# A change to a kernel

A Trainium2 kernel in Tile for eight cores. Each change is traced through the code before it is run; then its result is given, and at the end why.

## The kernel

This version passes the check below.

~~~python
import math
import concourse.bass as bass
from concourse import mybir
from concourse.libnrt import (
    PhysicalAddress,
    get_dma_mask_from_physical,
    logical_to_physical_core_id,
)
BF = mybir.dt.bfloat16
F32 = mybir.dt.float32
ALU = mybir.AluOpType
ACT = mybir.ActivationFunctionType
AX = mybir.AxisListType
ENG = mybir.EngineType
NB = 4
NWARM = 8
C = 128
L = 1024
KC = 8
EPS = 1e-5
def input_shard_spec():
    eight = ("core_a", "core_b", "hbm")
    return {"x": (eight, None, None), "ctx_4096": (eight, None, None)}
def kernel(tc, ins, outs):
    nc = tc.nc
    out = outs[0]
    x_d, y_d = ins["x"], ins["ctx_4096"]
    i0 = lambda n: ins["L0_xattn_" + n]
    i1 = lambda n: ins["L1_xattn_" + n]
    col = lambda ap: ap[:].unsqueeze(1)
    from contextlib import ExitStack
    with ExitStack() as es:
        cst = es.enter_context(tc.tile_pool(name="cst", bufs=1))
        wts = es.enter_context(tc.tile_pool(name="wts", bufs=1))
        big = es.enter_context(tc.tile_pool(name="big", bufs=1))
        wk2 = es.enter_context(tc.tile_pool(name="wk2", bufs=2))
        rcv = es.enter_context(tc.tile_pool(name="rcv", bufs=1))
        drm = es.enter_context(tc.tile_pool(name="drm", bufs=1, space=bass.MemoryType.DRAM))
        psS = es.enter_context(tc.tile_pool(name="psS", bufs=2, space=bass.MemoryType.PSUM))
        psP = es.enter_context(tc.tile_pool(name="psP", bufs=2, space=bass.MemoryType.PSUM))
        psM = es.enter_context(tc.tile_pool(name="psM", bufs=2, space=bass.MemoryType.PSUM))
        kp = lambda ap: ap[:, :].rearrange("(k p) n -> p k n", p=128)
        SC0 = 1.0 / math.sqrt(128.0)
        SC1 = 1.0 / math.sqrt(32.0)
        warm = cst.tile([128, 512], BF, name="warm")
        nc.vector.memset(warm[:], 0.0)
        wrm1 = cst.tile([128, 1], F32, name="wrm1")
        nc.scalar.activation(out=wrm1[:], in_=warm[:, 0:1], func=ACT.Exp)
        idb = cst.tile([128, 128], BF, name="idb")
        nc.gpsimd.memset(idb[:], 0.0)
        nc.gpsimd.affine_select(out=idb[:], in_=idb[:], compare_op=ALU.not_equal, fill=1.0,
                                base=0, pattern=[[-1, 128]], channel_multiplier=1)
        pw = psP.tile([128, 512], F32, name="pw", tag="p")
        for i in range(NWARM):
            nc.tensor.matmul(pw[:], lhsT=warm[:, 0:128], rhs=warm[:], start=True, stop=True)
        y = [big.tile([C, L], BF, name=f"y{b}") for b in range(NB)]
        x = [big.tile([C, L], BF, name=f"x{b}") for b in range(NB)]
        for b in range(NB):
            nc.sync.dma_start(out=y[b][:], in_=y_d[b, :, :])
        w0 = {}
        for n in ("Wk", "Wq", "Wo", "Wv"):
            w0[n] = cst.tile([C, C], BF, name="l0" + n)
            nc.scalar.dma_start(out=w0[n][:], in_=i0(n)[:, :])
        wk = wts.tile([128, KC, 256], BF, name="wk")
        wv = wts.tile([128, KC, 256], BF, name="wv")
        for b in range(NB):
            nc.sync.dma_start(out=x[b][:], in_=x_d[b, :, :])
        nc.sync.dma_start(out=wk[:], in_=kp(i1("Wk")))
        nc.sync.dma_start(out=wv[:], in_=kp(i1("Wv")))
        bk4 = cst.tile([4, C], BF, name="bk4")
        bq36 = cst.tile([36, C], BF, name="bq36")
        vb = cst.tile([C, 1], BF, name="vb")
        vbo = cst.tile([C, 1], BF, name="vbo")
        vgw = cst.tile([C, 1], BF, name="vgw")
        vgb = cst.tile([C, 1], BF, name="vgb")
        gwB = cst.tile([C, C], BF, name="gwB")
        nc.gpsimd.dma_start(out=bk4[:], in_=i0("bk")[:].unsqueeze(0).to_broadcast([4, C]))
        nc.gpsimd.dma_start(out=bq36[32:36, :], in_=i0("bq")[:].unsqueeze(0).to_broadcast([4, C]))
        msk = cst.tile([128, 8, 16], BF, name="msk")
        nc.gpsimd.memset(msk[:], 0.0)
        nc.gpsimd.affine_select(out=msk[:], in_=msk[:], compare_op=ALU.is_ge, fill=-1e30,
                                base=0, pattern=[[-16, 8], [0, 16]], channel_multiplier=1)
        nc.gpsimd.affine_select(out=msk[:], in_=msk[:], compare_op=ALU.is_ge, fill=-1e30,
                                base=15, pattern=[[16, 8], [0, 16]], channel_multiplier=-1)
        akv = cst.tile([128, KC, 32], BF, name="akv")
        aq = cst.tile([128, KC, 32], BF, name="aq")
        ao = cst.tile([128, KC, 32], BF, name="ao")
        bkv = cst.tile([128, 512], BF, name="bkv")
        bq = cst.tile([128, 1024], BF, name="bq")
        bo = cst.tile([128, 1024], BF, name="bo")
        yT = big.tile([128, KC, NB, 132], BF, name="yT")
        xT = big.tile([128, KC, NB, 132], BF, name="xT", tag="xT")
        S36 = cst.tile([128, 64], F32, name="S36")
        l36 = cst.tile([36, 128], F32, name="l36")
        r36 = cst.tile([36, NB, 128], F32, name="r36")
        Lc = cst.tile([1, 36], BF, name="Lc")
        nhalf = cst.tile([128, NB], F32, name="nhalf")
        onesN = cst.tile([128, 128], F32, name="onesN")
        negB = cst.tile([128, 128], BF, name="negB")
        sel = cst.tile([128, 8, 128], BF, name="sel")
        v = big.tile([128, NB, 8, 33], BF, name="v")
        nm = [cst.tile([128, 4, 32], BF, name=f"nm{i}") for i in range(2)]
        nc.vector.memset(yT[:, :, :, 128:129], 1.0)
        nc.vector.memset(bkv[0:32, :], 0.0)
        nc.vector.memset(S36[:], 0.0)
        nc.vector.memset(l36[:], 0.0)
        nc.vector.memset(r36[:], 0.0)
        nc.vector.memset(Lc[:], float(L))
        nc.vector.memset(xT[:, :, :, 128:129], 1.0)
        nc.vector.memset(onesN[:], 1.0 / (C * L))
        nc.vector.memset(negB[:], -1.0)
        nc.vector.memset(nhalf[:], -0.5)
        nc.vector.memset(aq[:], 0.0)
        nc.vector.memset(bq[0:32, :], 0.0)
        nc.vector.memset(ao[:], 0.0)
        nc.vector.memset(bo[0:32, :], 0.0)
        nc.vector.memset(v[:, :, :, 32:33], 1.0)
        for i in range(2):
            nc.vector.memset(nm[i][:], 0.0)
        nc.gpsimd.dma_start(out=akv[:, :, 0:16], in_=kp(i1("Ak")))
        nc.gpsimd.dma_start(out=akv[:, :, 16:32], in_=kp(i1("Av")))
        nc.gpsimd.dma_start(out=bkv[0:16, 0:256], in_=i1("Bk")[:, :])
        nc.gpsimd.dma_start(out=bkv[16:32, 256:512], in_=i1("Bv")[:, :])
        nc.gpsimd.dma_start(out=vb[:], in_=col(i0("bv")))
        nc.gpsimd.dma_start(out=vbo[:], in_=col(i0("bo")))
        nc.gpsimd.dma_start(out=vgw[:], in_=col(i0("gn_w")))
        nc.gpsimd.dma_start(out=vgb[:], in_=col(i0("gn_b")))
        nc.gpsimd.dma_start(out=gwB[:], in_=i0("gn_w")[:].unsqueeze(0).to_broadcast([C, C]))
        nc.gpsimd.dma_start(out=aq[:, :, 0:16], in_=kp(i1("Aq")))
        nc.gpsimd.dma_start(out=bq[0:16, :], in_=i1("Bq")[:, :])
        nc.gpsimd.dma_start(out=ao[:, :, 0:16], in_=kp(i1("Ao")))
        nc.gpsimd.dma_start(out=bo[0:16, :], in_=i1("Bo")[:, :])
        wq = [wts.tile([128, 2, 1024], BF, name=f"wq{h}") for h in range(4)]
        wo = [wts.tile([128, 2, 1024], BF, name=f"wo{h}") for h in range(4)]
        ld = lambda t, n, h: nc.sync.dma_start(
            out=t[h][:], in_=i1(n)[256 * h : 256 * h + 256, :].rearrange("(k p) n -> p k n", p=128))
        for h in range(4):
            ld(wq, "Wq", h)
        wT = cst.tile([128, 3, 128], BF, name="wT")
        wqkf = cst.tile([128, 256], F32, name="wqkf")
        cg = cst.tile([128, NB], F32, name="cg")
        vgw32 = cst.tile([128, 1], F32, name="vgw32")
        vgb32 = cst.tile([128, 1], F32, name="vgb32")
        gbD = cst.tile([128, 128], BF, name="gbD")
        d4 = lambda p0: idb[p0 : p0 + 4, p0 : p0 + 4].unsqueeze(2).to_broadcast([4, 4, 128])
        def l0_weights():
            ptw = psM.tile([128, 3, 128], BF, name="ptw", tag="m")
            for i, n in enumerate(("Wq", "Wk", "Wo")):
                nc.tensor.transpose(ptw[:, i, :], w0[n][:], idb[:])
            nc.scalar.copy(out=wT[:], in_=ptw[:])
            nc.scalar.copy(out=wqkf[:], in_=ptw[:, 0:2, :])
            nc.vector.tensor_tensor(out=r36[0:4, :, :], in0=bk4[:].unsqueeze(1).to_broadcast([4, 4, 128]),
                                    in1=d4(0), op=ALU.mult)
            nc.vector.tensor_copy(out=l36[32:36, :], in_=bq36[32:36, :])
        def flip(src, dst, b):
            pt = psM.tile([128, KC, 128], BF, name="pt", tag="m")
            for k in range(KC):
                nc.tensor.transpose(pt[:, k, :], src[b][:, 128 * k : 128 * k + 128], idb[:])
            nc.vector.tensor_copy(out=dst[:, :, b, 0:128], in_=pt[:])
        def gram(src, pg, b):
            for k in range(KC):
                nc.tensor.matmul(pg[:, b // 2, 132 * (b % 2) : 132 * (b % 2) + 129], lhsT=src[:, k, b, 0:128],
                                 rhs=src[:, k, b, 0:129], start=(k == 0), stop=(k == KC - 1))
        def parts(pg):
            w = pg[:, :, 0:264].rearrange("p i (j n) -> p i j n", n=132)
            return w[:, :, :, 0:128], w[:, :, :, 128:129]
        four = lambda t: t[:].rearrange("p (i j) n -> p i j n", i=2)
        pg = psS.tile([128, 2, 512], F32, name="pg", tag="s")
        for b in range(NB):
            flip(y, yT, b)
            if b == 1:
                l0_weights()
            gram(yT, pg, b)
        pgG, pgS = parts(pg)
        nc.vector.tensor_copy(
            out=S36[:].rearrange("p (r c) -> p r c", c=32)[:, :, 0:4].rearrange("p r (i j) -> p r i j", i=2),
            in_=pgS.squeeze(3).unsqueeze(1).to_broadcast([128, 2, 2, 2]))
        g = cst.tile([128, NB, 128], BF, name="g")
        nc.scalar.copy(out=four(g), in_=pgG)
        pr = psM.tile([128, 256], F32, name="pr", tag="m")
        nc.tensor.matmul(pr[0:36, :], lhsT=S36[:, 0:36], rhs=wqkf[:], start=True, stop=False)
        nc.tensor.matmul(pr[0:36, 128:256], lhsT=Lc[:], rhs=bk4[0:1, :], start=False, stop=True)
        p1 = psM.tile([128, NB, 128], F32, name="p1", tag="m")
        for b in range(NB):
            nc.tensor.matmul(p1[:, b, :], lhsT=g[:, b, :], rhs=wT[:, 1, :], start=True, stop=True)
        nc.vector.scalar_tensor_tensor(out=r36[32:36, :, :], in0=pr[32:36, 128:256].unsqueeze(1).to_broadcast([4, 4, 128]),
                                       scalar=SC0, in1=d4(32), op0=ALU.mult, op1=ALU.mult)
        nc.vector.tensor_scalar(out=l36[0:4, :], in0=pr[0:4, 0:128], scalar1=SC0, scalar2=None, op0=ALU.mult)
        t1 = cst.tile([128, NB, 128], BF, name="t1")
        nc.scalar.mul(out=t1[:], in_=p1[:], mul=SC0)
        pgx = psS.tile([128, 2, 512], F32, name="pgx", tag="s")
        for b in range(NB):
            flip(x, xT, b)
            gram(xT, pgx, b)
        pxG, pxS = parts(pgx)
        gx = cst.tile([128, NB, 128], F32, name="gx")
        nc.scalar.copy(out=four(gx), in_=pxG)
        sx = cst.tile([128, NB], F32, name="sx")
        nc.vector.tensor_copy(out=sx[:].rearrange("p (i j) -> p i j", i=2), in_=pxS.squeeze(3))
        rep = lambda t: t.unsqueeze(1).to_broadcast([128, NB, 128])
        ps = psM.tile([128, NB, 128], F32, name="ps", tag="m")
        nc.tensor.matmul(ps[:], lhsT=idb[:], rhs=rep(msk[:].rearrange("p a b -> p (a b)")), start=True, stop=False)
        nc.tensor.matmul(ps[:], lhsT=l36[:], rhs=r36[:], start=False, stop=False)
        nc.tensor.matmul(ps[:], lhsT=wT[:, 0, :], rhs=t1[:], start=False, stop=True)
        nm0 = cst.tile([128, NB], F32, name="nmx")
        nc.vector.tensor_reduce(out=nm0[:], in_=ps[:], axis=AX.X, op=ALU.max, negate=True)
        a_e = cst.tile([128, NB, 128], F32, name="a_e")
        a_s = cst.tile([128, NB], F32, name="a_s")
        for b in range(NB):
            nc.scalar.activation(out=a_e[:, b, :], in_=ps[:, b, :], func=ACT.Exp, bias=nm0[:, b : b + 1],
                                 accum_out=a_s[:, b : b + 1])
        a_r = cst.tile([128, NB], F32, name="a_r")
        nc.vector.reciprocal(out=a_r[:], in_=a_s[:])
        a_n = cst.tile([128, NB, 128], BF, name="a_n")
        nc.vector.tensor_tensor(out=a_n[:], in0=a_e[:], in1=a_r[:].unsqueeze(2).to_broadcast([128, NB, 128]), op=ALU.mult)
        pb = psM.tile([128, NB, 128], F32, name="pb", tag="m")
        for b in range(NB):
            nc.tensor.matmul(pb[:, b, :], lhsT=a_n[:, b, :], rhs=wT[:, 2, :], start=True, stop=True)
        b1 = cst.tile([128, NB, 128], BF, name="b1")
        nc.scalar.copy(out=b1[:], in_=pb[:])
        pm = psM.tile([128, NB, 128], F32, name="pm", tag="m")
        nc.tensor.matmul(pm[:], lhsT=idb[:], rhs=rep(idb[:]), start=True, stop=False)
        nc.tensor.matmul(pm[:], lhsT=w0["Wv"][:], rhs=b1[:], start=False, stop=True)
        m32 = cst.tile([128, NB, 128], F32, name="m32")
        nc.scalar.copy(out=m32[:], in_=pm[:])
        pcv = psM.tile([128, NB], F32, name="pcv", tag="m")
        for b in range(NB):
            nc.tensor.matmul(pcv[:, b : b + 1], lhsT=b1[:, b, :], rhs=vb[:], start=True, stop=True)
        cv2 = cst.tile([128, NB], F32, name="cv2")
        nc.vector.tensor_tensor(out=cv2[:], in0=pcv[:], in1=vbo[:].to_broadcast([128, NB]), op=ALU.add)
        pu0 = psM.tile([128, NB], F32, name="pu0", tag="m")
        for b in range(NB):
            nc.tensor.matmul(pu0[:, b : b + 1], lhsT=m32[:, b, :], rhs=sx[:, b : b + 1], start=True, stop=True)
        pz = psM.tile([128, NB, 128], F32, name="pz", tag="m")
        for b in range(NB):
            nc.tensor.matmul(pz[:, b, :], lhsT=gx[:, b, :], rhs=m32[:, b, :], start=True, stop=True)
        st = cst.tile([128, 2, NB], F32, name="st")
        sc = cst.tile([128, 2, NB], F32, name="sc")
        wv2 = cst.tile([128, NB], F32, name="wv2")
        zj = cst.tile([128, NB, 128], BF, name="zj")
        nc.vector.tensor_scalar(out=sc[:, 0, :], in0=cv2[:], scalar1=float(L), scalar2=None, op0=ALU.mult)
        nc.vector.tensor_copy(out=st[:, 0, :], in_=pu0[:])
        nc.vector.scalar_tensor_tensor(out=wv2[:], in0=st[:, 0, :], scalar=2.0, in1=sc[:, 0, :], op0=ALU.mult, op1=ALU.add)
        nc.vector.tensor_tensor(out=sc[:, 1, :], in0=wv2[:], in1=cv2[:], op=ALU.mult)
        for b in range(NB):
            nc.vector.scalar_tensor_tensor(out=zj[:, b, :], in0=pz[:, b, :], scalar=1.0, in1=m32[:, b, :],
                                           op0=ALU.mult, op1=ALU.mult, accum_out=st[:, 1, b : b + 1])
        pn = psM.tile([128, 2, NB], F32, name="pn0", tag="m")
        nc.tensor.matmul(pn[:], lhsT=onesN[:], rhs=sc[:], start=True, stop=False)
        nc.tensor.matmul(pn[:], lhsT=onesN[:], rhs=st[:], start=False, stop=True)
        mv = cst.tile([128, 2, NB], F32, name="mv")
        nc.vector.tensor_copy(out=mv[:], in_=pn[:])
        m2 = cst.tile([128, NB], F32, name="m2")
        nc.vector.tensor_tensor(out=m2[:], in0=mv[:, 0, :], in1=mv[:, 0, :], op=ALU.mult)
        ve = cst.tile([128, NB], F32, name="ve")
        nc.vector.scalar_tensor_tensor(out=ve[:], in0=mv[:, 1, :], scalar=EPS, in1=m2[:], op0=ALU.add, op1=ALU.subtract)
        rs = cst.tile([128, NB], F32, name="rs")
        nc.gpsimd.tensor_tensor(out=rs[:], in0=ve[:], in1=nhalf[:], op=ALU.pow)
        mg = cst.tile([128, NB, 128], F32, name="mg")
        nc.vector.tensor_tensor(out=mg[:], in0=m32[:], in1=rep(gwB[:]), op=ALU.mult)
        nc.vector.tensor_copy(out=vgw32[:], in_=vgw[:])
        nc.vector.tensor_copy(out=vgb32[:], in_=vgb[:])
        nc.vector.tensor_tensor(out=cg[:], in0=cv2[:], in1=vgw[:].to_broadcast([128, NB]), op=ALU.mult)
        nc.vector.tensor_scalar(out=gbD[:], in0=idb[:], scalar1=vgb32[:], scalar2=None, op0=ALU.mult)
        tt = cst.tile([128, NB], F32, name="tt")
        nc.vector.scalar_tensor_tensor(out=tt[:], in0=mv[:, 0, :], scalar=vgw32[:], in1=cg[:], op0=ALU.mult, op1=ALU.subtract)
        dr = cst.tile([128, NB], F32, name="dr")
        nc.vector.tensor_tensor(out=dr[:], in0=tt[:], in1=rs[:], op=ALU.mult)
        wp = cst.tile([128, NB, 128], BF, name="wp")
        dg = cst.tile([128, NB, 128], BF, name="dg")
        for b in range(NB):
            if b < 2:
                nc.vector.tensor_scalar(out=wp[:, b, :], in0=mg[:, b, :], scalar1=rs[:, b : b + 1], scalar2=None, op0=ALU.mult)
            else:
                nc.scalar.activation(out=wp[:, b, :], in_=mg[:, b, :], func=ACT.Identity, scale=rs[:, b : b + 1])
            nc.vector.scalar_tensor_tensor(out=dg[:, b, :], in0=idb[:], scalar=dr[:, b : b + 1], in1=gbD[:],
                                           op0=ALU.mult, op1=ALU.subtract)
        gbc = cst.tile([128, NB], F32, name="gbc")
        nc.vector.tensor_tensor(out=gbc[:], in0=vgb32[:].to_broadcast([128, NB]), in1=dr[:], op=ALU.subtract)
        x1T = big.tile([128, KC, NB, 128], BF, name="x1T", tag="xT")
        for b in range(NB):
            for h in range(2):
                po = (psP, psM)[h].tile([128, 4, 128], F32, name=f"po{h}", tag="pm"[h])
                for k in range(4):
                    kk = 4 * h + k
                    nc.tensor.matmul(po[:, k, :], lhsT=x[b][:, 128 * kk : 128 * kk + 128], rhs=wp[:, b, :],
                                     start=(k == 0), stop=False)
                nc.tensor.matmul(po[:], lhsT=negB[:], rhs=rep(dg[:, b, :]), start=False, stop=True)
                (nc.scalar.copy, nc.vector.tensor_copy)[h](out=x1T[:, 4 * h : 4 * h + 4, b, :], in_=po[:])
        for s in range(1, 4):
            nc.vector.tensor_copy(out=bkv[32 * s : 32 * s + 32, :], in_=bkv[0:32, :])
        kTr = big.tile([128, 2, NB * C], BF, name="kTr")
        kT = big.tile([128, 8, NB * C], BF, name="kT")
        kd = drm.tile([128, 2, NB * C], BF, name="kd")
        pu = psP.tile([128, 512], F32, name="pu", tag="p")
        for k in range(KC):
            s = k % 4
            nc.tensor.matmul(pu[32 * s : 32 * s + 32, :], lhsT=akv[:, k, :], rhs=yT[:, k, :, 0:128],
                             start=(k < 4), stop=(k >= 4))
        ukv = cst.tile([128, 512], BF, name="ukv")
        nc.scalar.mul(out=ukv[:], in_=pu[:], mul=2.0)
        for hh in range(2):
            pk = psP.tile([128, 512], F32, name="pk", tag="p")
            for k in range(KC):
                nc.tensor.matmul(pk[:], lhsT=wk[:, k, 128 * hh : 128 * hh + 128], rhs=yT[:, k, :, 0:128],
                                 start=(k == 0), stop=False)
            nc.tensor.matmul(pk[:], lhsT=bkv[:, 128 * hh : 128 * hh + 128], rhs=ukv[:], start=False, stop=True)
            nc.scalar.copy(out=kTr[:, hh, :], in_=pk[:])
            nc.sync.dma_start(out=kd[:, hh, :], in_=kTr[:, hh, :])
            for s in range(4):
                nc.sync.dma_start(out=kT[32 * s : 32 * s + 32, 4 * hh : 4 * hh + 4, :],
                                  in_=kd[:, hh, :].rearrange("(g d) t -> d g t", d=32))
        for h in range(4):
            ld(wo, "Wo", h)
        for b in range(NB):
            pv = psP.tile([128, 512], F32, name="pv", tag="p")
            for k in range(KC):
                nc.tensor.matmul(pv[:, 0:256], lhsT=yT[:, k, b, 0:128], rhs=wv[:, k, :],
                                 start=(k == 0), stop=False)
            nc.tensor.matmul(pv[:, 0:256], lhsT=ukv[:, 128 * b : 128 * b + 128], rhs=bkv[:, 256:512],
                             start=False, stop=True)
            nc.vector.tensor_copy(out=v[:, b, :, 0:32], in_=pv[:, 0:256].rearrange("p (g d) -> p g d", g=8))
        for s in range(4):
            if s:
                nc.gpsimd.tensor_copy(out=bq[32 * s : 32 * s + 32, :], in_=bq[0:32, :])
            nc.gpsimd.tensor_copy(
                out=sel[32 * s : 32 * s + 32, :, :],
                in_=idb[32 * s : 32 * s + 32, 32 * s : 32 * s + 8].unsqueeze(2).to_broadcast([32, 8, 128]),
            )
        for s in range(1, 4):
            nc.gpsimd.tensor_copy(out=bo[32 * s : 32 * s + 32, :], in_=bo[0:32, :])
        qT = [[wk2.tile([128, 4, 2 * C], BF, name=f"qT{hh}") for hh in range(2)] for _ in range(2)]
        def q_proj(pr_):
            xs = lambda k: x1T[:, k, 2 * pr_ : 2 * pr_ + 2, :]
            pu = psP.tile([128, 512], F32, name="puq", tag="p")
            for k in range(KC):
                s = k % 4
                nc.tensor.matmul(pu[32 * s : 32 * s + 32, 0:256], lhsT=aq[:, k, :], rhs=xs(k),
                                 start=(k < 4), stop=(k >= 4))
            uq = wk2.tile([128, 256], BF, name="uq")
            nc.scalar.mul(out=uq[:], in_=pu[:, 0:256], mul=2.0)
            for hh in range(2):
                for j in range(4):
                    ns = slice(128 * (4 * hh + j), 128 * (4 * hh + j) + 128)
                    pq = psP.tile([128, 512], F32, name="pq", tag="p")
                    for k in range(KC):
                        nc.tensor.matmul(pq[:, 0:256], lhsT=wq[k // 2][:, k % 2, ns], rhs=xs(k),
                                         start=(k == 0), stop=False)
                    nc.tensor.matmul(pq[:, 0:256], lhsT=bq[:, ns], rhs=uq[:], start=False, stop=True)
                    nc.scalar.copy(out=qT[pr_][hh][:, j, :], in_=pq[:, 0:256])
        recv = [rcv.tile([128, 7, w], BF, name=f"recv{i}") for i, w in enumerate((1024, 1024, 1024, 512, 512))]
        ob = [big.tile([128, 1024], BF, name=f"ob{b}") for b in range(NB)]
        ctxT = {}
        nmTs, cxs = {}, {}
        def nat(b, hh, half):
            pr_, bo_ = b // 2, 128 * (b % 2)
            ts = slice(128 * b, 128 * b + 128)
            pn = psS.tile([128, 2, 4, 128], F32, name="pn", tag="s")
            for j in range(4):
                for s in range(2):
                    pp = slice(32 * (2 * half + s), 32 * (2 * half + s) + 32)
                    nc.tensor.matmul(pn[:, s, j, :], lhsT=qT[pr_][hh][pp, j, bo_ : bo_ + 128],
                                     rhs=kT[pp, 4 * hh + j, ts], start=True, stop=True)
            nc.vector.tensor_reduce(out=nm[b % 2][:, 2 * half : 2 * half + 2, 4 * hh : 4 * hh + 4], in_=pn[:],
                                    axis=AX.X, op=ALU.max, negate=True)
        def nat_end(b):
            pt = psM.tile([128, 128], BF, name="pnt", tag="m")
            nc.tensor.transpose(pt[:], nm[b % 2][:].rearrange("p a b -> p (a b)"), idb[:])
            nmTs[b] = wk2.tile([128, 128], BF, name="nmT")
            nc.vector.tensor_copy(out=nmTs[b][:], in_=pt[:])
            cxs[b] = wk2.tile([128, 8, 4, 32], BF, name="cx")
        def sct(b, hh, half):
            pr_, bo_ = b // 2, 128 * (b % 2)
            ts = slice(128 * b, 128 * b + 128)
            pst = psS.tile([128, 2, 4, 128], F32, name="pst", tag="s")
            for j in range(4):
                for s in range(2):
                    pp = slice(32 * (2 * half + s), 32 * (2 * half + s) + 32)
                    nc.tensor.matmul(pst[:, s, j, :], lhsT=kT[pp, 4 * hh + j, ts],
                                     rhs=qT[pr_][hh][pp, j, bo_ : bo_ + 128], start=(j == 0), stop=False)
            for j in range(4):
                for s in range(2):
                    pp = slice(32 * (2 * half + s), 32 * (2 * half + s) + 32)
                    nc.tensor.matmul(pst[:, s, j, :], lhsT=sel[pp, 4 * hh + j, :], rhs=nmTs[b][pp, :],
                                     start=False, stop=(j == 3))
            pT = wk2.tile([128, 2, 4, 128], BF, name="pT", bufs=3)
            nc.scalar.activation(out=pT[:], in_=pst[:], func=ACT.Exp, scale=SC1)
            pc = psM.tile([128, 4, 2, 33], F32, name="pc", tag="m")
            for s in range(2):
                for j in range(4):
                    nc.tensor.matmul(pc[:, j, s, :], lhsT=pT[:, s, j, :], rhs=v[:, b, 4 * hh + j, :],
                                     start=True, stop=True)
            rc = wk2.tile([128, 4, 2, 1], F32, name="rc")
            nc.vector.reciprocal(out=rc[:], in_=pc[:, :, :, 32:33])
            nc.vector.tensor_tensor(out=cxs[b][:, 4 * hh : 4 * hh + 4, 2 * half : 2 * half + 2, :],
                                    in0=pc[:, :, :, 0:32],
                                    in1=rc[:].to_broadcast([128, 4, 2, 32]), op=ALU.mult)
        def sct_end(b):
            pt2 = psM.tile([128, KC, 128], BF, name="pt2", tag="m")
            cxf = cxs[b][:].rearrange("p c s d -> p (c s d)")
            for k in range(KC):
                nc.tensor.transpose(pt2[:, k, :], cxf[:, 128 * k : 128 * k + 128], idb[:])
            ctxT[b] = wk2.tile([128, KC, 128], BF, name="ctxT")
            nc.vector.tensor_copy(out=ctxT[b][:], in_=pt2[:])
        TILES = [(hh, half) for hh in range(2) for half in range(2)]
        def attn(b):
            nat_end(b)
            for t in TILES:
                sct(b, *t)
                if b + 1 < NB:
                    nat(b + 1, *t)
            sct_end(b)
        SW = 512
        def o_proj(b, cc):
            ct = ctxT[b]
            pu = psM.tile([128, 128], F32, name="puo", tag="m")
            for k in range(KC):
                s = k % 4
                nc.tensor.matmul(pu[32 * s : 32 * s + 32, :], lhsT=ao[:, k, :], rhs=ct[:, k, :],
                                 start=(k < 4), stop=(k >= 4))
            uo = wk2.tile([128, 128], BF, name="uo")
            nc.scalar.mul(out=uo[:], in_=pu[:], mul=2.0)
            for h in range(2):
                hs = slice(512 * h, 512 * h + 512)
                pf = psP.tile([128, 512], F32, name="pf", tag="p")
                nc.tensor.matmul(pf[:], lhsT=wp[:, b, :], rhs=x[b][:, hs], start=True, stop=False)
                for k in range(KC):
                    nc.tensor.matmul(pf[:], lhsT=ct[:, k, :], rhs=wo[k // 2][:, k % 2, hs], start=False, stop=False)
                nc.tensor.matmul(pf[:], lhsT=uo[:], rhs=bo[:, hs], start=False, stop=True)
                nc.scalar.activation(out=ob[b][:, hs], in_=pf[:], func=ACT.Identity, bias=gbc[:, b : b + 1])
                if b == NB - 1:
                    send(b, hs, 3 + h, cc)
            if b < NB - 1:
                send(b, slice(0, 1024), b, cc)
        def send(b, hs, i, cc):
            nc.scalar.dma_start(out=out[b, :, hs], in_=ob[b][:, hs])
            rv = recv[i]
            for arm in tc.SwitchCoreId([ENG.Pool], n=SW):
                me = arm.logical % 8
                root = logical_to_physical_core_id(arm.logical - me, arm.node_id_4, trn_type="TRN2")
                if me == 0:
                    inc = sum(
                        bin(get_dma_mask_from_physical(
                            logical_to_physical_core_id(arm.logical + r, arm.node_id_4, trn_type="TRN2"), root)).count("1")
                        for r in range(1, 8))
                    if i == 0:
                        cc.wait_entry_barrier(synchronizes=[rv[:]])
                    cc.wait_inc(cc.sems[i], inc, acquire=[rv[:]])
                else:
                    pa = PhysicalAddress.from_phys(root, node_id=arm.node_id_4)
                    cc.remote_dma(rv[:, me - 1, :], ob[b][:, hs], remote_sem=cc.sems[i],
                                  pid=pa.pnc, routing_id=pa.rid,
                                  dma_engine_mask=get_dma_mask_from_physical(arm.pa.phys, root))
            for arm in tc.SwitchCoreId([ENG.SP], n=SW):
                if arm.logical % 8 == 0:
                    nc.sync.dma_start(
                        out=out[:, :, :].rearrange("(r b) p h -> b p r h", b=NB)[b][:, 1:8, hs],
                        in_=rv[:])
        with tc.collective(replica_groups=[list(range(8))], shared_outs=[t[:] for t in recv], sems=len(recv)) as cc:
            q_proj(0)
            for t in TILES:
                nat(0, *t)
            attn(0)
            q_proj(1)
            attn(1)
            o_proj(0, cc)
            attn(2)
            o_proj(1, cc)
            attn(3)
            o_proj(2, cc)
            o_proj(3, cc)
~~~

## The check

Each version is built for the chip and then run in the instruction-level simulator with its race detector on. The run must end, and the outputs must be finite and agree with the reference within bounds. A version can fail by a data race, a semaphore race, a deadlock, NaN or inf, wrong values, a read of memory that it has not written, or a refusal by the build. The simulator fills memory that was never written with NaN and refuses most reads of bytes that still belong to an earlier tile. Tile gives a tile its slot at its first write; tiles of one tag take their slots in the order in which the code first writes them, while other ready work may be reordered; a deadlock over slots is found when the kernel is built. The race detector takes semaphore waits and drains, with what follows from them, as order. Queue order serves between TensorE's matmuls and transposes, except in the row-tile case below; on another engine it does not order a compute instruction's write after an earlier compute instruction's read, whatever the distance. It also counts as data races, when nothing orders them, two engines on one PSUM bank and 32-partition quadrant, reads included; two matmuls from different row tiles of one tiling mode into one bank and quadrant; and two Pool instructions in which different Q7 cores both read or both write the same 16 partitions, the cores being counted from each operand's start partition. A wait on an engine's compute instruction covers its earlier compute instructions. Most reads of SBUF or PSUM bytes last written under another tensor's name are refused, padding included.

## Change 1, to the kernel above

~~~diff
--- before.py
+++ after.py
@@ -61,6 +61,9 @@
         for n in ("Wk", "Wq", "Wo", "Wv"):
             w0[n] = cst.tile([C, C], BF, name="l0" + n)
             nc.scalar.dma_start(out=w0[n][:], in_=i0(n)[:, :])
+        akv = cst.tile([128, KC, 32], BF, name="akv")
+        nc.scalar.dma_start(out=akv[:, :, 0:16], in_=kp(i1("Ak")))
+        nc.scalar.dma_start(out=akv[:, :, 16:32], in_=kp(i1("Av")))
         wk = wts.tile([128, KC, 256], BF, name="wk")
         wv = wts.tile([128, KC, 256], BF, name="wv")
         for b in range(NB):
@@ -71,8 +74,8 @@
         bq36 = cst.tile([36, C], BF, name="bq36")
         vb = cst.tile([C, 1], BF, name="vb")
         vbo = cst.tile([C, 1], BF, name="vbo")
-        vgw = cst.tile([C, 1], BF, name="vgw")
-        vgb = cst.tile([C, 1], BF, name="vgb")
+        vgw32 = cst.tile([C, 1], F32, name="vgw32")
+        vgb32 = cst.tile([C, 1], F32, name="vgb32")
         gwB = cst.tile([C, C], BF, name="gwB")
         nc.gpsimd.dma_start(out=bk4[:], in_=i0("bk")[:].unsqueeze(0).to_broadcast([4, C]))
         nc.gpsimd.dma_start(out=bq36[32:36, :], in_=i0("bq")[:].unsqueeze(0).to_broadcast([4, C]))
@@ -82,7 +85,6 @@
                                 base=0, pattern=[[-16, 8], [0, 16]], channel_multiplier=1)
         nc.gpsimd.affine_select(out=msk[:], in_=msk[:], compare_op=ALU.is_ge, fill=-1e30,
                                 base=15, pattern=[[16, 8], [0, 16]], channel_multiplier=-1)
-        akv = cst.tile([128, KC, 32], BF, name="akv")
         aq = cst.tile([128, KC, 32], BF, name="aq")
         ao = cst.tile([128, KC, 32], BF, name="ao")
         bkv = cst.tile([128, 512], BF, name="bkv")
@@ -117,15 +119,13 @@
         nc.vector.memset(v[:, :, :, 32:33], 1.0)
         for i in range(2):
             nc.vector.memset(nm[i][:], 0.0)
-        nc.gpsimd.dma_start(out=akv[:, :, 0:16], in_=kp(i1("Ak")))
-        nc.gpsimd.dma_start(out=akv[:, :, 16:32], in_=kp(i1("Av")))
+        nc.gpsimd.dma_start(out=vb[:], in_=col(i0("bv")))
+        nc.gpsimd.dma_start(out=vbo[:], in_=col(i0("bo")))
+        nc.gpsimd.dma_start(out=vgw32[:], in_=col(i0("gn_w")))
+        nc.gpsimd.dma_start(out=vgb32[:], in_=col(i0("gn_b")))
+        nc.gpsimd.dma_start(out=gwB[:], in_=i0("gn_w")[:].unsqueeze(0).to_broadcast([C, C]))
         nc.gpsimd.dma_start(out=bkv[0:16, 0:256], in_=i1("Bk")[:, :])
         nc.gpsimd.dma_start(out=bkv[16:32, 256:512], in_=i1("Bv")[:, :])
-        nc.gpsimd.dma_start(out=vb[:], in_=col(i0("bv")))
-        nc.gpsimd.dma_start(out=vbo[:], in_=col(i0("bo")))
-        nc.gpsimd.dma_start(out=vgw[:], in_=col(i0("gn_w")))
-        nc.gpsimd.dma_start(out=vgb[:], in_=col(i0("gn_b")))
-        nc.gpsimd.dma_start(out=gwB[:], in_=i0("gn_w")[:].unsqueeze(0).to_broadcast([C, C]))
         nc.gpsimd.dma_start(out=aq[:, :, 0:16], in_=kp(i1("Aq")))
         nc.gpsimd.dma_start(out=bq[0:16, :], in_=i1("Bq")[:, :])
         nc.gpsimd.dma_start(out=ao[:, :, 0:16], in_=kp(i1("Ao")))
@@ -139,9 +139,8 @@
         wT = cst.tile([128, 3, 128], BF, name="wT")
         wqkf = cst.tile([128, 256], F32, name="wqkf")
         cg = cst.tile([128, NB], F32, name="cg")
-        vgw32 = cst.tile([128, 1], F32, name="vgw32")
-        vgb32 = cst.tile([128, 1], F32, name="vgb32")
         gbD = cst.tile([128, 128], BF, name="gbD")
+        nc.gpsimd.tensor_scalar(out=gbD[:], in0=idb[:], scalar1=vgb32[:], scalar2=None, op0=ALU.mult)
         d4 = lambda p0: idb[p0 : p0 + 4, p0 : p0 + 4].unsqueeze(2).to_broadcast([4, 4, 128])
         def l0_weights():
             ptw = psM.tile([128, 3, 128], BF, name="ptw", tag="m")
@@ -168,7 +167,7 @@
         pg = psS.tile([128, 2, 512], F32, name="pg", tag="s")
         for b in range(NB):
             flip(y, yT, b)
-            if b == 1:
+            if b == 2:
                 l0_weights()
             gram(yT, pg, b)
         pgG, pgS = parts(pg)
@@ -258,10 +257,7 @@
         nc.gpsimd.tensor_tensor(out=rs[:], in0=ve[:], in1=nhalf[:], op=ALU.pow)
         mg = cst.tile([128, NB, 128], F32, name="mg")
         nc.vector.tensor_tensor(out=mg[:], in0=m32[:], in1=rep(gwB[:]), op=ALU.mult)
-        nc.vector.tensor_copy(out=vgw32[:], in_=vgw[:])
-        nc.vector.tensor_copy(out=vgb32[:], in_=vgb[:])
-        nc.vector.tensor_tensor(out=cg[:], in0=cv2[:], in1=vgw[:].to_broadcast([128, NB]), op=ALU.mult)
-        nc.vector.tensor_scalar(out=gbD[:], in0=idb[:], scalar1=vgb32[:], scalar2=None, op0=ALU.mult)
+        nc.vector.tensor_tensor(out=cg[:], in0=cv2[:], in1=vgw32[:].to_broadcast([128, NB]), op=ALU.mult)
         tt = cst.tile([128, NB], F32, name="tt")
         nc.vector.scalar_tensor_tensor(out=tt[:], in0=mv[:, 0, :], scalar=vgw32[:], in1=cg[:], op0=ALU.mult, op1=ALU.subtract)
         dr = cst.tile([128, NB], F32, name="dr")
@@ -277,18 +273,8 @@
                                            op0=ALU.mult, op1=ALU.subtract)
         gbc = cst.tile([128, NB], F32, name="gbc")
         nc.vector.tensor_tensor(out=gbc[:], in0=vgb32[:].to_broadcast([128, NB]), in1=dr[:], op=ALU.subtract)
-        x1T = big.tile([128, KC, NB, 128], BF, name="x1T", tag="xT")
-        for b in range(NB):
-            for h in range(2):
-                po = (psP, psM)[h].tile([128, 4, 128], F32, name=f"po{h}", tag="pm"[h])
-                for k in range(4):
-                    kk = 4 * h + k
-                    nc.tensor.matmul(po[:, k, :], lhsT=x[b][:, 128 * kk : 128 * kk + 128], rhs=wp[:, b, :],
-                                     start=(k == 0), stop=False)
-                nc.tensor.matmul(po[:], lhsT=negB[:], rhs=rep(dg[:, b, :]), start=False, stop=True)
-                (nc.scalar.copy, nc.vector.tensor_copy)[h](out=x1T[:, 4 * h : 4 * h + 4, b, :], in_=po[:])
         for s in range(1, 4):
-            nc.vector.tensor_copy(out=bkv[32 * s : 32 * s + 32, :], in_=bkv[0:32, :])
+            nc.gpsimd.tensor_copy(out=bkv[32 * s : 32 * s + 32, :], in_=bkv[0:32, :])
         kTr = big.tile([128, 2, NB * C], BF, name="kTr")
         kT = big.tile([128, 8, NB * C], BF, name="kT")
         kd = drm.tile([128, 2, NB * C], BF, name="kd")
@@ -329,6 +315,16 @@
             )
         for s in range(1, 4):
             nc.gpsimd.tensor_copy(out=bo[32 * s : 32 * s + 32, :], in_=bo[0:32, :])
+        x1T = big.tile([128, KC, NB, 128], BF, name="x1T", tag="xT")
+        for b in range(NB):
+            for h in range(2):
+                po = (psP, psM)[h].tile([128, 4, 128], F32, name=f"po{h}", tag="pm"[h])
+                for k in range(4):
+                    kk = 4 * h + k
+                    nc.tensor.matmul(po[:, k, :], lhsT=x[b][:, 128 * kk : 128 * kk + 128], rhs=wp[:, b, :],
+                                     start=(k == 0), stop=False)
+                nc.tensor.matmul(po[:], lhsT=negB[:], rhs=rep(dg[:, b, :]), start=False, stop=True)
+                (nc.scalar.copy, nc.vector.tensor_copy)[h](out=x1T[:, 4 * h : 4 * h + 4, b, :], in_=po[:])
         qT = [[wk2.tile([128, 4, 2 * C], BF, name=f"qT{hh}") for hh in range(2)] for _ in range(2)]
         def q_proj(pr_):
             xs = lambda k: x1T[:, k, 2 * pr_ : 2 * pr_ + 2, :]
~~~

### Trace

1. Hunks in order.
- `akv` is allocated earlier, and its two loads move from the Pool queue to the ACT queue.
- `vgw`/`vgb` (BF) become `vgw32`/`vgb32` (F32), loaded directly.
- The old `akv` allocation is removed.
- The Pool DMA list is reordered: vector loads first, then `bkv`, then `aq` and the rest.
- The old `vgw32`/`vgb32` allocations go. `gbD` is computed on Pool, before `l0_weights`.
- `l0_weights()` runs at b == 2 instead of b == 1 (psM tag "m").
- Two DVE conversion copies and the DVE `gbD` go. `cg` reads `vgw32`.
- The `x1T`/`po` block leaves its place after `gbc`, and the `bkv` replication moves from DVE to Pool.
- The `x1T`/`po` block reappears after the `bo` replication (psP "p", psM "m", SBUF tag "xT").

2. `akv` on ACT. Is it fully written, and legal there? Columns 0:16 and 16:32 of `[128, KC, 32]` together cover all 32 columns for every k. An ACT DMA is HWDGE, and the Trainium skill's DMA page says that casting is SWDGE only, so Ak and Av must be bf16 in DRAM. Their dtype is not printed. `wk`, `wv`, `x`, `y` and the L0 matrices already load into BF tiles through SP or ACT, so those are bf16, and `ins` would have to mix types for Ak to differ. Each run is 16 elements; 128 partitions × 8 runs over 16 engines is 512 data descriptors each, far under 65,535. First reader: `lhsT=akv[:, k, :]` in the `pu` loop, after both loads by a tracked dependency.

3. `nc.gpsimd.dma_start(out=vgw32[:], in_=col(i0("gn_w")))`. The destination is F32 `[128,1]`. If gn_w is bf16 this casts, and it is issued from gpsimd, the engine where a cast is allowed; if it is F32, it is a plain copy. `gwB`, a BF tile, still loads gn_w from gpsimd, legal either way. The later reads on DVE are `vgw32[:].to_broadcast([128, NB])`, `scalar=vgw32[:]` and `vgb32[:].to_broadcast`, all at start partition 0, with DMA waits supplied by Tile. Does any reader of the old `vgw` or `vgb` remain? The DVE copies and the old `cg` were the readers, and the diff removes or rewrites each. bf16 to F32 is exact, so the numbers stay.

4. `nc.gpsimd.tensor_scalar(out=gbD[:], in0=idb[:], scalar1=vgb32[:], ...)`. All operands are in SBUF, the scalar is an F32 `[128,1]` pointer, and the output is BF; no PSUM is touched. `idb` comes from Pool's memset and `affine_select`, with core k on partitions 16k to 16k+15 in all three instructions. `vgb32` has its DMA issued earlier on Pool in code order. Could Pool block itself? The DMA waits on no compute, so the wait ends. `gbD` is next read by DVE `dg`, a cross-engine dependency that Tile tracks. The product of 1 or 0 with gn_b rounded to BF is what DVE gave.

5. The Pool core rule. Does `gbD` conflict with another Pool instruction? Writes: only `gbD` itself, partitions 0 to 127. Reads: `idb[:]` from start 0, so core 2 reads `idb` partitions 32 to 47. Later `sel` at s = 1 reads `idb[32:64, 32:40]`; counted from its start partition, core 0 reads partitions 32 to 47, and at s = 3 core 0 reads 96 to 111. Columns 32:40 of those rows are among the bytes `gbD` reads. Taken literally, "different Q7 cores both read ... the same 16 partitions" describes this pair. A read after a read needs no data dependency. `pow` lies between in code order, but it waits on DVE's `ve`, and no DVE instruction before `ve` reads `gbD`. So no data dependency orders `gbD` before `sel`.

6. How far does that count? Neither instruction writes bytes that the other touches, so the values cannot change. The Trainium skill's GPSIMD page names the hazard as one core reading what a different core wrote in the preceding instruction; it does not name two reads. The check's wording does name two reads, so this stays an open risk of a data race, not a certain one.

7. The `bkv` replication on Pool: s = 1, 2, 3 each read `bkv[0:32, :]` with cores 0 and 1, the same cores every time. They write 32:64, 64:96 and 96:128, disjoint. Rows 0:32 come from the DVE memset and two Pool-queue DMAs, and Tile waits for all of them. Rows outside the two loaded blocks are zeros from the memset, so nothing unwritten is copied. The readers, the `pk` closing matmul and the `pv` closing matmul with `lhsT=ukv`, need all four quarters and are traced after the copies. No Pool instruction reads what another core just wrote: s = 2 reads rows 0:32, not s = 1's output. Among these three copies, this one closes on bytes.

8. `l0_weights` at b == 2. Tag "m" has 2 slots. The new order of first writes is pt(y0), pt(y1), pt(y2), ptw, pt(y3), then pr and p1. `ptw` reuses the slot of pt(y1), which frees after its DVE copy. Both ACT copies read `ptw`, then pr takes its slot. The consumers `wqkf`, `wT`, `r36[0:4]` and `l36[32:36]` are all read after the loop, from `pr` onward. `pg` is in psS and untouched by the transposes. Its order of b groups is unchanged.

9. The moved `x1T` block. Tag "p" previously ran pw, po0 ×4, pu, pk, pk, pv ×4, puq; now pw, pu, pk, pk, pv ×4, po0 ×4, puq. Each `pu`, `pk` and `pv` is evacuated by ACT or DVE without needing a later "p" tile: `ukv` reads pu before the closing pk matmul, and holding pu plus one pk takes 2 slots. The first po0 waits for a pv copy, the second for the next. Tag "m" holds only po1 across this span, after `pz` and `pn0`. No cycle forms.

10. `x1T` takes the "xT" slot, one buffer. The last reads of `xT` are `gram(xT, pgx, b)` at b = 3, long before. Does the K/V block read `xT`? It reads only `yT`, so nothing is overwritten. `x1T` is `[128, 8, 4, 128]`; b 0..3 and h 0..1 write all 8 k-groups. `q_proj(0)` follows in code order. In the `po` matmuls, `start=(k == 0)` clears the bank once, k = 1..3 overwrite fresh columns, and `negB` adds. The content is unchanged by the move.

11. Space: `vgw` and `vgb`, two small tiles, go and nothing large is added; no sum is needed. The removed DVE copies and DVE `gbD` carried no manual semaphore. The collective section and its `sems` are unaltered.

12. Weighing: slots, PSUM groups, coverage and dtypes close. The riskiest new access is the Pool read of `idb[:]` for `gbD` beside the `sel` reads by other cores. It is read-only on both sides, and no write to `idb` follows `nc.gpsimd.affine_select(out=idb[:], ...)`, so its bytes cannot differ. A strict count of two Pool reads would make it a data race, the second possibility. The forecast is a pass, with that reservation.

Verdict before the run: it passes the check (chance of passing: 64 in 100).

### Result

The version passed the check.

## Why change 1 passed

A near version read memory that it had not written, or went out of bounds:

~~~text
concourse.bass_interp.WorkerFailure: Worker process crashed during simulation: 1 (exit code 1), 2 (exit code 1), 3 (exit code 1), 4 (exit code 1), 5 (exit code 1), 6 (exit code 1), 7 (exit code 1), 8 (exit code 1)
Worker 1 raised RuntimeError: Attempt to read data for sbuf tensor gbD_247 (id: 61) accessed memory that's uninitialized
(The other workers' errors are in this exception's `raised`, and on stderr.)
~~~

From that version to this one:

~~~diff
--- before.py
+++ after.py
@@ -141,4 +141,5 @@
         cg = cst.tile([128, NB], F32, name="cg")
         gbD = cst.tile([128, 128], BF, name="gbD")
+        nc.gpsimd.tensor_scalar(out=gbD[:], in0=idb[:], scalar1=vgb32[:], scalar2=None, op0=ALU.mult)
         d4 = lambda p0: idb[p0 : p0 + 4, p0 : p0 + 4].unsqueeze(2).to_broadcast([4, 4, 128])
         def l0_weights():
@@ -273,5 +274,4 @@
         gbc = cst.tile([128, NB], F32, name="gbc")
         nc.vector.tensor_tensor(out=gbc[:], in0=vgb32[:].to_broadcast([128, NB]), in1=dr[:], op=ALU.subtract)
-        nc.gpsimd.tensor_scalar(out=gbD[:], in0=idb[:], scalar1=vgb32[:], scalar2=None, op0=ALU.mult)
         for s in range(1, 4):
             nc.gpsimd.tensor_copy(out=bkv[32 * s : 32 * s + 32, :], in_=bkv[0:32, :])
~~~

The risky spot is the move of `gbD` to Pool, because `gbD` must be written before its first reader in code order. That reader is `nc.vector.scalar_tensor_tensor(out=dg[:, b, :], in0=idb[:], ..., in1=gbD[:], ...)`. Here the `nc.gpsimd.tensor_scalar(out=gbD[:], ...)` stands right after the tile is allocated, before `l0_weights`. It also follows the traced writes of its inputs, `affine_select(out=idb[:])` and the DMA into `vgb32`.

The deciding rule comes from the code and from Tile's access history, which derives dependencies in the order in which accesses are traced. A write traced first becomes a read-after-write wait; a write traced after the read gives the read nothing to wait for.

The near version had the same instruction after `gbc`, behind the four `dg` reads. Its message, "sbuf tensor gbD_247 ... uninitialized", names that tile, and its only readers are the four `dg` instructions. Moving the one line turns that failure into the pass.

The other moves hold likewise. `akv` and `bkv` are fully written before the K/V block. `x1T` is written before `q_proj(0)`, and the K/V block reads `yT` and neither `xT` nor `x1T`, so the late reuse of the "xT" slot harms nothing.

The trace in hindsight. The forecast was right. Step 4 decided it: it placed the `gbD` write, its inputs and the `dg` reader, though it treated the order as ordinary tracking.

Step 2 is false in "512 data descriptors each": 128 × 8 = 1024 runs over 16 engines is 64 per engine for each load. The limit is still far off. Its bf16 claim for Ak and Av was a guess about unprinted dtypes; the accepted ACT loads support it.

Steps 5 and 6 left open the two Pool reads of `idb` by different cores. The run reported no race there. It settles nothing about the chip.

To carry over. When a producer moves to another engine or place in a Tile kernel, find the first reader in code order and check that the write is traced before it. In straight code, Tile's own tracking makes a read wait only for a write it has already seen.
